# Constant loads and the wait for the projection stores moved across the boundary between the projection and attention phases; bounds dropped from the packed expert-window load

A Trainium2 kernel in raw Bass, reviewed for correctness before it was run.

## The reference

~~~python
import numpy as np
import jax
import jax.numpy as jnp
def _softmax(x, axis=-1):
    return jax.nn.softmax(x, axis=axis)
def _gelu(x):
    return jax.nn.gelu(x, approximate=True)
def _silu(x):
    return jax.nn.silu(x)
def _sigmoid(x):
    return jax.nn.sigmoid(x)
def _layernorm(x, axis=-1, eps=1e-05):
    m = jnp.mean(x, axis=axis, keepdims=True)
    v = jnp.var(x, axis=axis, keepdims=True)
    return (x - m) / jnp.sqrt(v + eps)
def _scatter_add(tgt, idx, src, axis=0):
    return tgt.at[idx].add(src)
def _segment_sum(src, seg, n):
    return jax.ops.segment_sum(src, seg, n)
kernel_name = 'mk_xattn_ffn_d1_seqx_r8_b92c80'
def setup_inputs(seed: int=0):
    np.random.seed(seed)
    _w = jnp.asarray
    def _rec_inputs():
        import jax
        import jax.numpy as jnp
        _rk = jax.random.key(seed)
        x = 7.22e-05 + 1 * jax.random.normal(jax.random.fold_in(_rk, 1), (64, 64, 256), jnp.float32)
        _lenS = 64 - jax.random.randint(jax.random.fold_in(_rk, 7), (64,), 0, max(1, 64 // 4) + 1, jnp.int32)
        _lenS2 = 64 - jax.random.randint(jax.random.fold_in(_rk, 8), (64,), 0, max(1, 64 // 4) + 1, jnp.int32)
        _ctx_2048P = jax.random.normal(jax.random.fold_in(_rk, 11), (64, 16, 256), jnp.float32)
        _ctx_2048c = jax.random.dirichlet(jax.random.fold_in(_rk, 511), 0.3 * jnp.ones((16,), jnp.float32), (64, 64))
        _ctx_2048t = jnp.einsum('bsk,bkd->bsd', _ctx_2048c, _ctx_2048P)
        _ctx_2048t = _ctx_2048t * jax.lax.rsqrt(jnp.mean(jnp.square(_ctx_2048t)) + 1e-12) * 0.953939
        ctx_2048 = 4.13588e-05 + 0.999923 * (_ctx_2048t + 0.3 * jax.random.normal(jax.random.fold_in(_rk, 611), (64, 64, 256), jnp.float32))
        return (x, ctx_2048)
    x, ctx_2048 = _rec_inputs()
    def _L0_xattn_setup():
        import jax, jax.numpy as jnp
        import numpy as np
        import math
        EMBED = 256
        HEADS = 32
        GROUPS = 8
        GROUP_HEADS = HEADS // GROUPS
        HEAD_DIM = EMBED // HEADS
        B, S = (4, 128)
        key = jax.random.key(seed)
        ks = jax.random.split(key, 8)
        sc = 0.02
        return {'q': jax.random.normal(ks[0], (B, S, EMBED), jnp.float32), 'k': jax.random.normal(ks[1], (B, S, EMBED), jnp.float32), 'v': jax.random.normal(ks[2], (B, S, EMBED), jnp.float32), 'Wq': jax.random.normal(ks[3], (EMBED, EMBED), jnp.float32) * sc, 'Wk': jax.random.normal(ks[4], (GROUPS * HEAD_DIM, EMBED), jnp.float32) * sc, 'Wv': jax.random.normal(ks[5], (GROUPS * HEAD_DIM, EMBED), jnp.float32) * sc, 'Wfc': jax.random.normal(ks[6], (EMBED, EMBED), jnp.float32) * sc, 'bfc': jnp.zeros((EMBED,), jnp.float32)}
    _L0_xattn_all = _L0_xattn_setup()
    _L0_xattn_in = {k: v for k, v in _L0_xattn_all.items() if k in ('Wq', 'Wk', 'Wv', 'Wfc', 'bfc')}
    del _L0_xattn_all
    def _L0_ffn_setup():
        import jax, jax.numpy as jnp
        import numpy as np
        from jax import lax
        TOP_K = 2
        N_EXPERTS = 8
        key = jax.random.key(seed)
        ks = jax.random.split(key, 7)
        B, S, H, I, E = (4, 256, 256, 176, N_EXPERTS)
        s_h = 1.0 / np.sqrt(H)
        s_i = 1.0 / np.sqrt(I)
        return {'hidden_states': jax.random.normal(ks[0], (B, S, H), jnp.float32), 'gate_w': jax.random.normal(ks[1], (E, H), jnp.float32) * s_h, 'w1': jax.random.normal(ks[2], (E, H, 2 * I), jnp.float32) * s_h, 'w2': jax.random.normal(ks[3], (E, I, H), jnp.float32) * s_i, 'sw1': jax.random.normal(ks[4], (I, H), jnp.float32) * s_h, 'sw2': jax.random.normal(ks[5], (I, H), jnp.float32) * s_h, 'sw3': jax.random.normal(ks[6], (H, I), jnp.float32) * s_i}
    _L0_ffn_all = _L0_ffn_setup()
    _L0_ffn_in = {k: v for k, v in _L0_ffn_all.items() if k in ('gate_w', 'w1', 'w2', 'sw1', 'sw2', 'sw3')}
    del _L0_ffn_all
    return {'x': x, 'ctx_2048': ctx_2048, 'L0_xattn_Wq': _L0_xattn_in['Wq'], 'L0_xattn_Wk': _L0_xattn_in['Wk'], 'L0_xattn_Wv': _L0_xattn_in['Wv'], 'L0_xattn_Wfc': _L0_xattn_in['Wfc'], 'L0_xattn_bfc': _L0_xattn_in['bfc'], 'L0_ffn_gate_w': _L0_ffn_in['gate_w'], 'L0_ffn_w1': _L0_ffn_in['w1'], 'L0_ffn_w2': _L0_ffn_in['w2'], 'L0_ffn_sw1': _L0_ffn_in['sw1'], 'L0_ffn_sw2': _L0_ffn_in['sw2'], 'L0_ffn_sw3': _L0_ffn_in['sw3']}
def reference(x, ctx_2048, L0_xattn_Wq, L0_xattn_Wk, L0_xattn_Wv, L0_xattn_Wfc, L0_xattn_bfc, L0_ffn_gate_w, L0_ffn_w1, L0_ffn_w2, L0_ffn_sw1, L0_ffn_sw2, L0_ffn_sw3):
    import jax
    import jax.numpy as jnp
    def _L0_xattn_ref(q, k, v, Wq, Wk, Wv, Wfc, bfc):
        import jax, jax.numpy as jnp
        import numpy as np
        import math
        EMBED = 256
        HEADS = 32
        GROUPS = 8
        GROUP_HEADS = HEADS // GROUPS
        HEAD_DIM = EMBED // HEADS
        B, S = (4, 128)
        N, S_, _ = q.shape
        qh = (q @ Wq.T).reshape(N, S_, HEADS, HEAD_DIM).transpose(0, 2, 1, 3)
        kh = (k @ Wk.T).reshape(N, S_, GROUPS, HEAD_DIM).transpose(0, 2, 1, 3)
        vh = (v @ Wv.T).reshape(N, S_, GROUPS, HEAD_DIM).transpose(0, 2, 1, 3)
        kh = jnp.repeat(kh, GROUP_HEADS, axis=1)
        vh = jnp.repeat(vh, GROUP_HEADS, axis=1)
        score = jnp.einsum('bhqd,bhkd->bhqk', qh, kh) / math.sqrt(HEAD_DIM)
        attn = jax.nn.softmax(score, axis=-1)
        out = jnp.einsum('bhqk,bhkd->bhqd', attn, vh)
        out = out.transpose(0, 2, 1, 3).reshape(N, S_, EMBED)
        return out @ Wfc.T + bfc
    def _L0_ffn_ref(hidden_states, gate_w, w1, w2, sw1, sw2, sw3):
        import jax, jax.numpy as jnp
        import numpy as np
        from jax import lax
        TOP_K = 2
        N_EXPERTS = 8
        B, S, H = hidden_states.shape
        x = hidden_states.reshape(-1, H)
        T = x.shape[0]
        logits = jnp.einsum('th,eh->te', x.astype(jnp.float32), gate_w.astype(jnp.float32))
        scores = jax.nn.softmax(logits, axis=-1)
        topk_w, topk_idx = lax.top_k(scores, TOP_K)
        topk_w = topk_w / (topk_w.sum(-1, keepdims=True) + 1e-20)
        topk_w = topk_w.astype(hidden_states.dtype)
        cw = jnp.zeros((T, N_EXPERTS), hidden_states.dtype).at[jnp.arange(T)[:, None], topk_idx].add(topk_w)
        def body(acc, ew):
            w1e, w2e, cwe = ew
            h = x @ w1e
            g, u = jnp.split(h, 2, axis=-1)
            y = jax.nn.silu(g) * u @ w2e
            return (acc + cwe[:, None] * y, None)
        moe, _ = lax.scan(body, jnp.zeros_like(x), (w1, w2, cw.T))
        moe = moe.reshape(B, S, H)
        shared = jnp.einsum('bsi,hi->bsh', jax.nn.silu(jnp.einsum('bsh,ih->bsi', hidden_states, sw1)) * jnp.einsum('bsh,ih->bsi', hidden_states, sw2), sw3)
        return moe + shared
    x = x + _L0_xattn_ref(_layernorm(x, axis=-1), ctx_2048, ctx_2048, L0_xattn_Wq, L0_xattn_Wk, L0_xattn_Wv, L0_xattn_Wfc, L0_xattn_bfc)
    x = x + _L0_ffn_ref(_layernorm(x, axis=-1), L0_ffn_gate_w, L0_ffn_w1, L0_ffn_w2, L0_ffn_sw1, L0_ffn_sw2, L0_ffn_sw3)
    return x
_drawn_inputs = setup_inputs
def setup_inputs(seed=0):
    import zlib
    import numpy as np
    out = dict(_drawn_inputs(seed))
    spreads = {'L0_xattn_bfc': (0.0, 0.1)}
    factors = {'L0_xattn_Wq': 4.81, 'L0_xattn_Wk': 5.024}
    for name, (base, spread) in spreads.items():
        noise = np.random.default_rng([zlib.crc32(name.encode()), seed]).standard_normal(out[name].shape)
        drawn = base * np.exp(spread * noise) if base else spread * noise
        out[name] = jnp.asarray(drawn.astype(out[name].dtype))
    for name, factor in factors.items():
        out[name] = (out[name] * factor).astype(out[name].dtype)
    return out
~~~

## The kernel before

This version passed the check below.

Parts that the change does not touch are left out, as marked.

~~~python
import math
from contextlib import ExitStack
import concourse.bass as bass
from concourse import mybir
F32 = mybir.dt.float32
BF16 = mybir.dt.bfloat16
I32 = mybir.dt.int32
U32 = mybir.dt.uint32
ALU = mybir.AluOpType
ACT = mybir.ActivationFunctionType
AX = mybir.AxisListType
P = 128
BATCH, SEQ, EMBED = 64, 64, 256
TOKENS = BATCH * SEQ
TILES = TOKENS // P
HALVES = EMBED // P
HEADS, GROUPS, HEAD_DIM = 32, 8, 8
KV = GROUPS * HEAD_DIM
CHUNK_TILES = 4
CHUNK = CHUNK_TILES * P
CHUNKS = TOKENS // CHUNK
RUN = CHUNK_TILES * SEQ
SCALE = 1.0 / math.sqrt(HEAD_DIM)
EPS = 1e-5
Q_PART = (0, 0, 0, 1, 1, 2)
K_PART = (0, 1, 2, 0, 1, 0)
UNITS = 4
HP = HEADS // 2
EXPERTS, INNER, TOP_K = 8, 176, 2
INNER_B = INNER - P
def run_slots(eng, total, first, period, slot):
    turns = (total - first) // period
    while turns > 0 and first + turns * period > total - 1:
        turns -= 1
    if turns < 2:
        return 0
    for s in range(first):
        slot(s, 0)
    if turns > 0:
        with eng.Fori(0, turns) as r:
            for i in range(period):
                slot(first + i, r)
    return first + turns * period
def held(eng, value):
    return value if isinstance(value, int) else eng.to_reg(value)
class Sizes:
    pass
def load_operands(sp, io, keep, c, b):
    q_op, k_op, qkv_in = keep.q_op, keep.k_op, keep.qkv_in
    for a in range(2):
        for n in range(len(Q_PART)):
            rows = slice(64 * a + HEAD_DIM * n, 64 * a + HEAD_DIM * (n + 1))
            sp.dma_start(k_op[b][rows, :, a, :],
                         io.k_dram[K_PART[n] * KV:(K_PART[n] + 1) * KV, bass.ds(c, 1),
                                   a * RUN:(a + 1) * RUN]
                         .rearrange("(g d) c n -> d g (c n)", d=HEAD_DIM)).then_inc(qkv_in[b], 16)
            sp.dma_start(q_op[b][rows, :, :],
                         io.q_dram[Q_PART[n] * EMBED:(Q_PART[n] + 1) * EMBED, bass.ds(c, 1),
                                   a * RUN:(a + 1) * RUN]
                         .rearrange("(h d) c n -> d h (c n)", d=HEAD_DIM)).then_inc(qkv_in[b], 16)
def project_phase(nc, ctx0, io, keep):
    with ExitStack() as ctx:
        def sb(name, shape, dt):
            return ctx.enter_context(nc.sbuf_tensor(name, shape, dt))
        def psum(name, shape, dt):
            return ctx.enter_context(nc.psum_tensor(name, shape, dt))
        def sem(name):
            return ctx.enter_context(nc.semaphore(name))
# ... lines 69 to 81 left out
        k_parts = sb("k_parts", [KV, 2, 3, CHUNK], BF16)
        k_rest = sb("k_rest", [KV, CHUNK], F32)
        v_t = sb("v_t", [P, 2, CHUNK], F32)
        xt_ps = [psum(f"xt_ps{i}", [P, CHUNK], F32) for i in range(HALVES)]
        q_ps = [psum(f"q_ps{i}", [P, CHUNK], F32) for i in range(HALVES)]
        kv_ps = psum("kv_ps", [P, CHUNK], F32)
        v_ps = psum("v_ps", [P, CHUNK_TILES, KV], F32)
        weights_in = sem("weights_in")
        x_in, ctx_in = [sem(f"x_in{b}") for b in range(2)], [sem(f"ctx_in{b}") for b in range(2)]
        stats_done, stats_ready, eps_added, rstd_ready, half_set = (
            sem("stats_done"), sem("stats_ready"), sem("eps_added"), sem("rstd_ready"), sem("half_set"))
        xn_ready, xt_done, xt_ready = sem("xn_ready"), sem("xt_done"), sem("xt_ready")
        q_done, kv_done, vt_done = sem("q_done"), sem("kv_done"), sem("vt_done")
        q1_ready, q_rest_ready, q2_ready, q3_ready = (
            sem("q1_ready"), sem("q_rest_ready"), sem("q2_ready"), sem("q3_ready"))
        k1_ready, k_rest_ready, k2_ready, k3_ready = (
            sem("k1_ready"), sem("k_rest_ready"), sem("k2_ready"), sem("k3_ready"))
        v_t_ready, v_ready = sem("v_t_ready"), sem("v_ready")
        blocks_set, bias_added = sem("blocks_set"), sem("bias_added")
        zeros_set = sem("zeros_set")
        stored = [sem(f"stored{b}") for b in range(2)]
        STORED = 2 * 16
        block = ctx.enter_context(nc.Block())
        @block.sync
        def _(sp):
            def load_x(k, c, b):
                if k >= 2:
                    sp.wait_ge(stats_ready, CHUNK_TILES * (c - 1))
                sp.dma_start(x_sb[:, bass.ds(c * CHUNK_TILES, CHUNK_TILES), :],
                             io.x[bass.ds(c * CHUNK, CHUNK), :].rearrange("(i p) f -> p i f", p=P)
                             ).then_inc(x_in[b], 16)
            def load_context(k, c, b):
                if k >= 2:
                    sp.wait_ge(kv_done, c - 1)
                sp.dma_start(ctx_t[:, b], io.ctx_t[bass.ds(c * P, P)]).then_inc(ctx_in[b], 16)
            def store(c, b):
                sp.wait_ge(q3_ready, HALVES * (c + 1))
                sp.dma_start(io.q_dram[:, bass.ds(c, 1)].rearrange("(t p) c n -> p t (c n)", p=P),
                             q_parts[:, b].rearrange("p t h n -> p (t h) n")).then_inc(stored[b], 16)
                sp.wait_ge(k3_ready, c + 1)
                sp.dma_start(io.k_dram[:, bass.ds(c, 1)].rearrange("(t p) c n -> p t (c n)", p=KV),
                             k_parts[:, b]).then_inc(stored[b], 16)
            def slot(k, r):
                s = k + 2 * r
                if k == 0:
                    load_x(0, 0, 0)
                if k <= CHUNKS - 2:
                    load_x(k + 1, s + 1, (k + 1) % 2)
                if k == 0:
                    sp.dma_start(ident[:], io.ident).then_inc(weights_in, 16)
                    sp.dma_start(wq[:], io.wq).then_inc(weights_in, 16)
                if k >= 3:
                    if k == CHUNKS - 1:
                        sp.wait_ge(stored[(k - 3) % 2], STORED * ((k - 3) // 2))
                    store(s - 3, (k - 3) % 2)
                if k <= CHUNKS - 1:
                    load_context(k, s, k % 2)
                if k == 0:
                    sp.dma_start(wkv[:], io.wkv).then_inc(weights_in, 16)
                    sp.dma_start(bias_sb[:], io.bias.partition_broadcast(P)).then_inc(weights_in, 16)
                    sp.dma_start(blank_rows[:], io.blank_rows).then_inc(weights_in, 16)
                if k == CHUNKS - 1:
                    sp.wait_ge(zeros_set, 4)
                    load_operands(sp, io, keep, 0, 0)
            for s in range(run_slots(sp, CHUNKS, 3, 2, slot), CHUNKS + 3):
                slot(s, 0)
            for b in range(2):
                sp.wait_ge(stored[b], STORED * (CHUNKS // 2))
        @block.gpsimd
        def _(pool):
            nc.gpsimd.memset(minus_half[:], -0.5).then_inc(half_set, 1)
            pool.wait_ge(half_set, 1)
            def reciprocal_deviation(c):
                b = c % 2
                pool.wait_ge(stats_ready, CHUNK_TILES * (c + 1))
                if c >= 2:
                    pool.wait_ge(xn_ready, CHUNK_TILES * (c - 1))
                nc.gpsimd.tensor_scalar(var_eps[:, b], mean_var[:, b, :, 1], EPS, None, ALU.add
                                        ).then_inc(eps_added, 1)
                pool.wait_ge(eps_added, c + 1)
                nc.gpsimd.tensor_tensor(rstd[:, b], var_eps[:, b], minus_half[:], ALU.pow
                                        ).then_inc(rstd_ready, 1)
            def add_bias(c):
                pool.wait_ge(xn_ready, CHUNK_TILES * (c + 1))
                tiles = slice(c * CHUNK_TILES, (c + 1) * CHUNK_TILES)
                nc.gpsimd.tensor_tensor(x_sb[:, tiles, :], x_sb[:, tiles, :],
                                        bias_sb[:].unsqueeze(1).to_broadcast([P, CHUNK_TILES, EMBED]), ALU.add
                                        ).then_inc(bias_added, 1)
            for c in range(CHUNKS + 2):
# ... lines 171 to 178 left out
                if c == len(keep.zeroed):
                    pool.wait_ge(zeros_set, c)
                    pool.wait_ge(bias_added, c - 1)
                    for a in range(2):
                        if a == 1:
                            pool.wait_ge(blocks_set, len(keep.v_op))
                        rows = slice(a * SEQ, (a + 1) * SEQ)
                        for v_op in keep.v_op:
                            ones = v_op[rows, :, :, 16 * a + 8:16 * a + 16].rearrange("p i g d -> p (i g) d")
# ... lines 188 to 192 left out
        def _(dve):
            def moments(k, c, b, turn):
                dve.wait_ge(x_in[b], 16 * (turn + 1))
                for i in range(CHUNK_TILES):
                    nc.vector.bn_stats(stats[:, b, i, :], x_sb[:, bass.ds(c * CHUNK_TILES + i, 1), :]
                                       ).then_inc(stats_done, 1)
                for i in range(CHUNK_TILES):
# ... lines 200 to 203 left out
            def normalise(k, c, b):
# ... lines 205 to 207 left out
                for i in range(CHUNK_TILES):
                    nc.vector.tensor_scalar(xn[:, b, i, :], x_sb[:, bass.ds(c * CHUNK_TILES + i, 1), :],
                                            mean_var[:, b, i, 0:1], rstd[:, b, i:i + 1],
                                            ALU.subtract, ALU.mult).then_inc(xn_ready, 1)
# ... lines 212 to 230 left out
            def keep_values(c):
                dve.wait_ge(vt_done, c + 1)
                nc.vector.tensor_copy(keep.v_all[:, bass.ds(c * CHUNK_TILES, CHUNK_TILES), :], v_ps[:]
                                      ).then_inc(v_ready, 1)
            def slot(k, r):
# ... lines 236 to 249 left out
        def _(act):
# ... lines 251 to 259 left out
            def split_large(k, c, b, turn):
                if k >= 2:
                    act.wait_ge(stored[b], STORED * turn)
                for h in range(HALVES):
                    act.wait_ge(q_done, HALVES * c + h + 1)
# ... lines 265 to 324 left out
            def slot(k, r):
                s = k + 2 * r
                if k <= CHUNKS - 1:
                    transpose_x(k, s, k % 2)
                if 1 <= k <= CHUNKS:
                    project(k - 1, s - 1, (k - 1) % 2, (k - 1) // 2 + r)
                if k >= 2:
                    transpose_v(k - 2, s - 2, k % 2)
            for s in range(run_slots(pe, CHUNKS, 3, 2, slot), CHUNKS + 2):
                slot(s, 0)
def attention_phase(nc, ctx0, io, keep):
    with ExitStack() as ctx:
        def sb(name, shape, dt):
            return ctx.enter_context(nc.sbuf_tensor(name, shape, dt))
        def psum(name, shape, dt):
            return ctx.enter_context(nc.psum_tensor(name, shape, dt))
        def sem(name):
            return ctx.enter_context(nc.semaphore(name))
        x_sb, ident = keep.x_sb, keep.ident
        q_op, k_op = keep.q_op, keep.k_op
        v_op, qkv_in, v_placed = keep.v_op, keep.qkv_in, sem("v_placed")
        w_out = sb("w_out", [P, 2, EMBED], F32)
        select = sb("select", [SEQ, HP, P], BF16)
        ident_b = sb("ident_b", [P, P], BF16)
        row_max = sb("row_max", [P, 2, 2 * HP], F32)
        minus_max = sb("minus_max", [P, 2, 2, 2 * HP], BF16)
        max_t = sb("max_t", [SEQ, 2, P], BF16)
        probs = sb("probs", [P, UNITS, 512], F32)
        pv_sb = sb("pv_sb", [P, 512], F32)
        recip = sb("recip", [P, 2 * HP], F32)
        heads_out = sb("heads_out", [P, 2, P], F32)
        heads_t = sb("heads_t", [P, 2, 2, SEQ], F32)
        score_ps = [psum(f"score_ps{b}", [P, 512], F32) for b in range(2)]
        shift_ps = [psum(f"shift_ps{b}", [P, 512], F32) for b in range(2)]
        pv_ps = psum("pv_ps", [P, 512], F32)
        nat_ps = psum("nat_ps", [P, 512], F32)
        misc_ps = psum("misc_ps", [P, 512], F32)
        max_ps = misc_ps[:].bitcast(BF16)[0:SEQ, 0:P]
        back_ps = misc_ps[:, 0:2 * P]
        out_ps = psum("out_ps", [P, EMBED], F32)
        xn_all = keep.xn_all
        moments = sb("a_moments", [P, 2, 6], F32)
        mean_var = sb("a_mean_var", [P, 2, 2], F32)
        var_eps, rstd = sb("a_var_eps", [P, 2], F32), sb("a_rstd", [P, 2], F32)
        minus_half = sb("a_minus_half", [P, 1], F32)
        centred = sb("centred", [P, 2, EMBED], F32)
        consts_in, identb_ready = sem("consts_in"), sem("identb_ready")
        half_set, moments_done, mean_ready, eps_ready = (
            sem("a_half_set"), sem("a_moments_done"), sem("a_mean_ready"), sem("a_eps_ready"))
        rstd_ready, centred_ready, xn_ready = sem("a_rstd_ready"), sem("a_centred_ready"), sem("a_xn_ready")
        scores_done, max_ready, hi_ready, minus_ready = (
            sem("scores_done"), sem("max_ready"), sem("hi_ready"), sem("minus_ready"))
        max_t_done, max_t_ready = sem("max_t_done"), sem("max_t_ready")
        shifted_done, probs_ready = sem("shifted_done"), sem("probs_ready")
        pv_done, pv_ready = sem("pv_done"), sem("pv_ready")
        nat_done, recip_ready, heads_ready = sem("nat_done"), sem("recip_ready"), sem("heads_ready")
        back_done, heads_t_ready = sem("back_done"), sem("heads_t_ready")
        out_done, x_ready = sem("out_done"), sem("x_ready")
        LOADS = 2 * (2 * len(Q_PART))
        PERIOD = 2 * CHUNK_TILES
        block = ctx.enter_context(nc.Block())
        @block.sync
        def _(sp):
            sp.dma_start(select[:], io.select).then_inc(consts_in, 16)
            sp.dma_start(w_out[:], io.wfc).then_inc(consts_in, 16)
            load_operands(sp, io, keep, 1, 1)
            sp.wait_ge(keep.blank_set, 1)
            for src, dst in keep.prefetch:
                sp.dma_start(dst, src).then_inc(keep.prefetched, 16)
            with sp.Fori(1, CHUNKS // 2) as r:
                for b in range(2):
                    sp.wait_ge(pv_done, CHUNK_TILES * (2 * r + b - 1))
                    load_operands(sp, io, keep, 2 * r + b, b)
            sp.wait_ge(keep.prefetched, 16 * len(keep.prefetch))
        @block.gpsimd
        def _(pool):
            nc.gpsimd.memset(minus_half[:], -0.5).then_inc(half_set, 1)
            pool.wait_ge(half_set, 1)
            def normalise(k, r):
                p, b = k + 2 * r, k % 2
                now, before = held(pool, p + 1), held(pool, p - 1)
                pool.wait_ge(half_set, 1)
                pool.wait_ge(mean_ready, now)
                if k >= 2:
                    pool.wait_ge(xn_ready, before)
                nc.gpsimd.tensor_scalar(var_eps[:, b:b + 1], mean_var[:, b, 1:2], EPS, None, ALU.add
                                        ).then_inc(eps_ready, 1)
                nc.gpsimd.tensor_tensor(centred[:, b:b + 1, :], x_sb[:, bass.ds(p, 1), :],
                                        mean_var[:, b:b + 1, 0:1].to_broadcast([P, 1, EMBED]), ALU.subtract
                                        ).then_inc(centred_ready, 1)
# ... lines 415 to 422 left out
                pool.wait_ge(centred_ready, now)
                nc.gpsimd.tensor_tensor(xn_all[:, bass.ds(p, 1), 0:EMBED], centred[:, b:b + 1, :],
                                        rstd[:, b:b + 1].unsqueeze(2).to_broadcast([P, 1, EMBED]), ALU.mult
                                        ).then_inc(xn_ready, 1)
# ... lines 427 to 429 left out
        def _(pe):
            pe.wait_ge(consts_in, 32)
            pe.wait_ge(identb_ready, 1)
            def scores(k, p, us, kc, turn):
                b, i = kc
# ... lines 435 to 446 left out
            def transpose_max(k, p):
                tile, before = held(pe, p + 1), held(pe, p - 1)
                pe.wait_ge(identb_ready, 1)
                pe.wait_ge(minus_ready, tile)
                if k >= 2:
# ... lines 452 to 454 left out
            def shifted(k, p, u, kc):
# ... lines 456 to 460 left out
                for g in (2 * u, 2 * u + 1):
# ... lines 462 to 465 left out
                    for j in range(2):
                        last = nc.tensor.matmul(out[:, j * P:(j + 1) * P], select[:, 2 * g + j, :],
                                                max_t[:, k % 2, :], start=False, stop=(j == 1))
                last.then_inc(shifted_done, 1)
# ... lines 470 to 498 left out
            def project_out(k, p):
# ... lines 500 to 502 left out
                for jj in range(2):
                    last = nc.tensor.matmul(out_ps[:], heads_t[:, jj].rearrange("p a q -> p (a q)"),
                                            w_out[:, jj], start=(jj == 0), stop=(jj == 1))
                last.then_inc(out_done, 1)
            def slot(k, r):
# ... lines 508 to 574 left out
        def _(dve):
            dve.wait_ge(consts_in, 32)
            nc.vector.tensor_copy(ident_b[:], ident[:]).then_inc(identb_ready, 1)
            def place_values(k, c, b, used):
                if k >= CHUNK_TILES:
                    dve.wait_ge(pv_done, used)
                tiles = bass.ds(c * CHUNK_TILES, CHUNK_TILES)
                for a in range(2):
                    rows = slice(a * SEQ, (a + 1) * SEQ)
                    last = nc.vector.tensor_copy(
                        v_op[b][rows, :, :, 16 * a:16 * a + 8],
                        keep.v_all[rows, tiles, :].rearrange("p i (g d) -> p i g d", g=GROUPS))
                last.then_inc(v_placed, 1)
            def maxima(k, p, us):
                for u in us:
# ... lines 590 to 592 left out
                    nc.vector.reduce_max(row_max[:, k % 2, 8 * u:8 * u + 8],
                                         score_ps[u % 2][:].rearrange("p (n t) -> p n t", t=SEQ), AX.X
                                         ).then_inc(max_ready, 1)
            def negate_maxima(k, p):
# ... lines 597 to 610 left out
            def normalise(k, p):
# ... lines 612 to 619 left out
                nc.vector.tensor_tensor(
                    heads_out[:].rearrange("p a (n d) -> p n a d", d=HEAD_DIM),
                    nat_ps[:].rearrange("p (n a m) -> p n a m", a=2, m=16)[:, :, :, 0:8],
                    recip[:].rearrange("p (n a) -> p n a", a=2).unsqueeze(3).to_broadcast([P, HP, 2, HEAD_DIM]),
                    ALU.mult).then_inc(heads_ready, 1)
            def add_residual(k, p):
                dve.wait_ge(out_done, p + 1)
                nc.vector.tensor_tensor(x_sb[:, bass.ds(p, 1), :], out_ps[:].unsqueeze(1),
                                        x_sb[:, bass.ds(p, 1), :], ALU.add).then_inc(x_ready, 1)
            def take_moments(k, p):
                dve.wait_ge(x_ready, p + 1)
                if k >= 2:
                    dve.wait_ge(mean_ready, p - 1)
                nc.vector.bn_stats(moments[:, k % 2], x_sb[:, bass.ds(p, 1), :]).then_inc(moments_done, 1)
            def take_mean(k, p):
                now, before = held(dve, p + 1), held(dve, p - 1)
                dve.wait_ge(identb_ready, 1)
                dve.wait_ge(moments_done, now)
                if k >= 2:
# ... lines 639 to 665 left out
MAX_TILES = TOKENS * TOP_K // P + EXPERTS - 1
SHARED = EXPERTS
WINDOW, WINDOW_FIRST = 7, 4
WINDOWS = len(range(WINDOW_FIRST, MAX_TILES - WINDOW + 1, 4))
ROW = EMBED + 1
WAYS = 4
EARLY = 8
SHARED_FIRST = 24
def routing_phase(nc, ctx0, io, keep):
    with ExitStack() as ctx:
        def sb(name, shape, dt):
            return ctx.enter_context(nc.sbuf_tensor(name, shape, dt))
        def psum(name, shape, dt):
            return ctx.enter_context(nc.psum_tensor(name, shape, dt))
        def sem(name):
            return ctx.enter_context(nc.semaphore(name))
        x_sb, ident, xn_all = keep.x_sb, keep.ident, keep.xn_all
        NE = TILES * EXPERTS
# ... lines 684 to 694 left out
        PAD = TILES // 2
# ... lines 696 to 712 left out
        step, exp_done, mask_ready, ranked = sem("r_step"), sem("r_exp_done"), sem("r_mask_ready"), sem("r_ranked")
        block = ctx.enter_context(nc.Block())
        @block.sync
        def _(sp):
# ... lines 717 to 720 left out
        def _(pool):
# ... lines 722 to 729 left out
            for t in range(EARLY):
                nc.gpsimd.indirect_dma_start(
                    io.sorted_x, bass.IndirectOffsetOnAxis(ap=keep.row[:, 0, t:t + 1], axis=0),
                    xn_all[:, t, :], None).then_inc(keep.sorted_in, 16)
        @block.scalar
# ... lines 735 to 799 left out
        def _(dve):
            def copy_logits(c):
                dve.wait_ge(logit_done, c + 1)
                nc.vector.tensor_copy(logits[:, bass.ds(c * CHUNK_TILES, CHUNK_TILES), :], logit_ps[:]
                                      ).then_inc(logit_ready, 1)
            for c in range(CHUNKS):
# ... lines 806 to 843 left out
            LEFT = EXPERTS // 2
# ... lines 845 to 870 left out
            then(nc.vector.tensor_copy(keep.tile_expert[:], of_tile_sum[:]))
            then(nc.vector.tensor_copy(window_sum[:], of_tile_sum[:, WINDOW_FIRST:MAX_TILES - WINDOW + 1:4]))
            for n in range(1, WINDOW):
                then(nc.vector.scalar_tensor_tensor(
                    window_sum[:], of_tile_sum[:, WINDOW_FIRST + n:MAX_TILES - WINDOW + 1 + n:4],
                    float(EXPERTS ** n), window_sum[:], ALU.mult, ALU.add))
            then(nc.vector.tensor_copy(keep.windows[:], window_sum[:]))
def ffn_phase(nc, ctx0, io, keep):
    with ExitStack() as ctx:
        def sb(name, shape, dt):
            return ctx.enter_context(nc.sbuf_tensor(name, shape, dt))
        def psum(name, shape, dt):
            return ctx.enter_context(nc.psum_tensor(name, shape, dt))
        def sem(name):
            return ctx.enter_context(nc.semaphore(name))
# ... lines 886 to 905 left out
        GROUP = 4
# ... lines 907 to 909 left out
        ITEMS = TILES + MAX_TILES
        COMBINE_LAG = 4
        EXPERT_END = SHARED_FIRST + MAX_TILES
# ... lines 913 to 916 left out
        def pipeline(eng, stages, ahead=None, straight=None):
# ... lines 918 to 938 left out
            for s in range(ITEMS, ITEMS + lag):
                slot(s, 0)
        block = ctx.enter_context(nc.Block())
        @block.sync
        def _(sp):
            def load(k, r):
# ... lines 945 to 950 left out
                if is_sorted(k):
                    if k == SHARED_FIRST:
                        sp.wait_ge(sorted_in, 16 * TOP_K * TILES)
                    sp.dma_start(x_in[way][:], io.sorted_x[bass.ds((k - SHARED_FIRST + WAYS * r) * P, P), :]
                                 ).then_inc(x_loaded[way], 16)
                else:
                    sp.dma_start(x_in[way][:, 0:EMBED].unsqueeze(1), xn_all[:, bass.ds(tile_of(k, r), 1), 0:EMBED]
                                 ).then_inc(x_loaded[way], 16)
            pipeline(sp, [load])
# ... lines 960 to 965 left out
        def _(pool):
            for n in range(TOP_K):
# ... lines 968 to 972 left out
                for t in range(EARLY if n == 0 else 0, TILES):
                    nc.gpsimd.indirect_dma_start(
                        io.sorted_x, bass.IndirectOffsetOnAxis(ap=keep.row[:, n, t:t + 1], axis=0),
                        xn_all[:, t, :], None).then_inc(sorted_in, 16)
            def scatter(k, r):
                if is_sorted(k):
# ... lines 979 to 981 left out
                    nc.gpsimd.indirect_dma_start(
                        io.token_y, bass.IndirectOffsetOnAxis(ap=y_rows[k % WAYS][:], axis=0),
                        y_sb[k % WAYS][:], None).then_inc(y_stored[k % WAYS], 16)
            pipeline(pool, [scatter])
            for way in range(WAYS):
                pool.wait_ge(y_stored[way], 16 * len(range(way, MAX_TILES, WAYS)))
            for g in range(TILES // GROUP):
                tiles = slice(g * GROUP, (g + 1) * GROUP)
                pool.dma_start(chosen[:, tiles].rearrange("p t n f -> p t (n f)"),
                               io.token_y[0:TOP_K * TOKENS, :].rearrange("(t p n) f -> p t (n f)", p=P, n=TOP_K)
                               [:, tiles, :]).then_inc(returned[g], 16)
        @block.tensor
        def _(pe):
            def transpose_x(k, r):
                b, way = k % 2, k % WAYS
                pe.wait_ge(x_loaded[way], 16 * (k // WAYS + 1 + r))
                if k >= 2:
                    pe.wait_ge(xt_ready, k + WAYS * r - 1)
                for h in range(HALVES):
                    last = nc.tensor.transpose(xt_ps[b][:, h], x_in[way][:, h * P:(h + 1) * P], ident[:])
                last.then_inc(xt_done, 1)
            experts = {}
            def find_experts(k, r, slots):
                window = None if slots == 1 else pe.value_load(
                    keep.windows[0:1, bass.ds(r, 1)], min_val=0, max_val=EXPERTS ** WINDOW - 1)
                for n, item in enumerate(range(k - 3, k + slots - 1)):
                    if not is_sorted(item):
                        experts[item] = slice(SHARED, SHARED + 1)
                    elif window is not None:
                        experts[item] = bass.ds(pe.snap((window >> (3 * n)) & (EXPERTS - 1),
                                                        min_val=0, max_val=EXPERTS - 1), 1)
                    elif slots == 1 and r == 0 and item not in fresh:
                        fresh.add(item)
                        experts[item] = bass.ds(pe.value_load(
                            keep.tile_expert[0:1, item - SHARED_FIRST:item - SHARED_FIRST + 1],
                            min_val=0, max_val=EXPERTS - 1), 1)
            fresh = set()
            def up(k, r):
                b, e = k % 2, experts[k]
                pe.wait_ge(xt_ready, k + WAYS * r + 1)
                if k >= 2:
                    pe.wait_ge(act_ready, k + WAYS * r - 1)
                for h in range(HALVES):
                    last = nc.tensor.matmul(up_ps[b][:], x_t[b][:, h], w_up[:, h, e, :],
                                            start=(h == 0), stop=(h == HALVES - 1))
# ... lines 1027 to 1067 left out
        def _(dve):
# ... lines 1069 to 1086 left out
            def output(k, r):
# ... lines 1088 to 1091 left out
                else:
                    t = bass.ds(tile_of(k, r), 1)
                    nc.vector.tensor_tensor(x_sb[:, t, :], y_ps[b][:].unsqueeze(1), x_sb[:, t, :], ALU.add
                                            ).then_inc(y_ready, 1)
# ... lines 1096 to 1118 left out
def cross_attention_experts(nc, io):
    with ExitStack() as ctx:
        def sb(scope, name, shape, dt):
            return scope.enter_context(nc.sbuf_tensor(name, shape, dt))
        def scratch(name, shape, dt):
            return nc.dram_tensor(name, shape, dt, kind="Internal").ap()
        io.q_dram = scratch("q_dram", [3 * EMBED, CHUNKS, CHUNK], BF16)
        io.k_dram = scratch("k_dram", [3 * KV, CHUNKS, CHUNK], BF16)
        io.sorted_x = scratch("sorted_x", [MAX_TILES * P, ROW], F32)
        io.token_y = scratch("token_y", [TOP_K * TOKENS + WAYS * P, EMBED], F32)
        keep = Sizes()
        keep.x_sb = sb(ctx, "x_sb", [P, TILES, EMBED], F32)
        keep.ident = sb(ctx, "ident", [P, P], F32)
        keep.xn_all = sb(ctx, "xn_all", [P, TILES, ROW], F32)
        keep.gate = sb(ctx, "gate", [P, HALVES, EXPERTS], F32)
        keep.before = sb(ctx, "before", [P, P], BF16)
        keep.expert_iota = sb(ctx, "expert_iota", [P, EXPERTS], F32)
        keep.tile_iota = sb(ctx, "tile_iota", [1, MAX_TILES], F32)
        keep.token_rows = sb(ctx, "token_rows", [P, TOP_K, TILES], I32)
        keep.prefetched = ctx.enter_context(nc.semaphore("prefetched"))
        with ExitStack() as attention:
            keep.bias_sb = sb(attention, "bias_sb", [P, EMBED], F32)
            keep.q_op = [sb(attention, f"q_op{b}", [P, HEADS, RUN], BF16) for b in range(2)]
            keep.k_op = [sb(attention, f"k_op{b}", [P, GROUPS, 2, RUN], BF16) for b in range(2)]
            keep.v_op = [sb(attention, f"v_op{b}", [P, CHUNK_TILES, GROUPS, 32], F32) for b in range(2)]
            keep.v_all = sb(attention, "v_all", [P, TILES, KV], F32)
            keep.qkv_in = [ctx.enter_context(nc.semaphore(f"qkv_in{b}")) for b in range(2)]
            keep.blank = sb(attention, "blank", [P, WAYS, ROW], F32)
            keep.blank_set = ctx.enter_context(nc.semaphore("blank_set"))
            keep.zeroed = [op[:].rearrange("p h n -> p (h n)") for op in keep.q_op]
            keep.zeroed += [op[:].rearrange("p g a n -> p (g a n)") for op in keep.k_op]
            keep.zeroed += [op[:].rearrange("p i g m -> p (i g m)").bitcast(BF16) for op in keep.v_op]
            keep.zeroed.append(keep.blank[:].rearrange("p w f -> p (w f)").bitcast(BF16))
            keep.prefetch = [(io.gate, keep.gate[:]), (io.before, keep.before[:]),
                             (io.expert_iota, keep.expert_iota[:]), (io.tile_iota, keep.tile_iota[:]),
                             (io.token_rows, keep.token_rows[:])]
            for t in range(0, MAX_TILES, WAYS):
                n = min(WAYS, MAX_TILES - t)
                keep.prefetch.append((keep.blank[:, 0:n, :],
                                      io.sorted_x[t * P:(t + n) * P, :].rearrange("(t p) f -> p t f", p=P)))
            project_phase(nc, ctx, io, keep)
            attention_phase(nc, ctx, io, keep)
        keep.w_up = sb(ctx, "w_up", [P, HALVES, EXPERTS + 1, 2 * INNER], F32)
        keep.w_down = sb(ctx, "w_down", [P, EXPERTS + 1, EMBED], F32)
        keep.w_down_b = sb(ctx, "w_down_b", [INNER_B, EXPERTS + 1, EMBED], F32)
        keep.row = sb(ctx, "row", [P, TOP_K, TILES], I32)
        keep.weight = sb(ctx, "weight", [P, TOP_K, TILES], F32)
        keep.windows = sb(ctx, "windows", [1, WINDOWS], I32)
        keep.tile_expert = sb(ctx, "tile_expert", [1, MAX_TILES], I32)
        keep.rows_set = ctx.enter_context(nc.semaphore("rows_set"))
        keep.sorted_in = ctx.enter_context(nc.semaphore("sorted_in"))
        routing_phase(nc, ctx, io, keep)
        ffn_phase(nc, ctx, io, keep)
def kernel(**inputs):
# ... lines 1173 to 1178 left out
    def at(name):
        return _np.asarray(inputs[name])
    pairs = (CHUNKS, CHUNK_TILES, 2, SEQ, HALVES, P)
    w1 = at("L0_ffn_w1").reshape(EXPERTS, HALVES, P, 2 * INNER).transpose(2, 1, 0, 3)
    shared_up = rows_first(_np.concatenate([at("L0_ffn_sw1"), at("L0_ffn_sw2")]), 2 * INNER)
    w_down = _np.concatenate([at("L0_ffn_w2"), at("L0_ffn_sw3").T[None]]).transpose(1, 0, 2)
    token = _np.arange(P)
    row = _np.arange(SEQ)
    select = _np.zeros((SEQ, HP, 2, SEQ), _np.uint16)
    select[row, (row % 32) // 2, row % 2] = 0x3F80
    arrays = {
        "in_x": at("x").reshape(TOKENS, EMBED),
# ... lines 1191 to 1200 left out
        "in_ident": _np.eye(P, dtype=_np.float32),
        "in_select": select.reshape(SEQ, HP, P),
        "in_before": _np.where(token[:, None] < token[None], 0x3F80, 0).astype(_np.uint16),
        "in_expert_iota": _np.tile(_np.arange(EXPERTS, dtype=_np.float32), (P, 1)),
# ... lines 1205 to 1212 left out
    for name in arrays:
        arrays[name] = a = _np.ascontiguousarray(arrays[name])
        access[name] = nc.dram_tensor(name, a.shape, _mybir.dt.from_np(a.dtype), kind="ExternalInput").ap()
    io.x, io.ctx_t, io.wq, io.wkv = access["in_x"], access["in_ctx_t"], access["in_wq"], access["in_wkv"]
    io.wfc, io.bias, io.gate = access["in_wfc"], access["in_bias"], access["in_gate"]
    io.w_up, io.w_down, io.w_down_b = access["in_w_up"], access["in_w_down"], access["in_w_down_b"]
    io.ident, io.select, io.before = access["in_ident"], access["in_select"].bitcast(BF16), access["in_before"].bitcast(BF16)
    io.token_rows, io.blank_rows = access["in_token_rows"], access["in_blank_rows"]
    io.expert_iota, io.tile_iota = access["in_expert_iota"], access["in_tile_iota"]
    io.out = nc.dram_tensor("out", (TOKENS, EMBED), F32, kind="ExternalOutput").ap()
    cross_attention_experts(nc, io)
    r = _run(nc, [arrays], core_ids=[0])
    return r.results[0]["out"].reshape(BATCH, SEQ, EMBED)
~~~

## The change

The change shortens the seam between projection and attention. `select` and `w_out` become tensors kept across both phases and are loaded in projection slot `CHUNKS - 1`. The wait for the final `q_dram`/`k_dram` stores moves from the end of the projection block into the sync queue of attention, just before the operand loads that need those stores, so the other engines start attention earlier. In the expert phase the packed window word is loaded without declared bounds, because each 3-bit field is masked and bounded when it is snapped.

~~~diff
--- before.py
+++ after.py
@@ -42,8 +42,9 @@
                 slot(first + i, r)
     return first + turns * period
 def held(eng, value):
     return value if isinstance(value, int) else eng.to_reg(value)
+STORED = 2 * 16
 class Sizes:
     pass
 def load_operands(sp, io, keep, c, b):
     q_op, k_op, qkv_in = keep.q_op, keep.k_op, keep.qkv_in
@@ -98,10 +99,9 @@
             sem("k1_ready"), sem("k_rest_ready"), sem("k2_ready"), sem("k3_ready"))
         v_t_ready, v_ready = sem("v_t_ready"), sem("v_ready")
         blocks_set, bias_added = sem("blocks_set"), sem("bias_added")
         zeros_set = sem("zeros_set")
-        stored = [sem(f"stored{b}") for b in range(2)]
-        STORED = 2 * 16
+        stored = keep.stored
         block = ctx.enter_context(nc.Block())
         @block.sync
         def _(sp):
             def load_x(k, c, b):
@@ -140,14 +140,15 @@
                     sp.dma_start(wkv[:], io.wkv).then_inc(weights_in, 16)
                     sp.dma_start(bias_sb[:], io.bias.partition_broadcast(P)).then_inc(weights_in, 16)
                     sp.dma_start(blank_rows[:], io.blank_rows).then_inc(weights_in, 16)
                 if k == CHUNKS - 1:
+                    sp.dma_start(keep.select[:], io.select).then_inc(keep.consts_in, 16)
+                    sp.dma_start(keep.w_out[:], io.wfc).then_inc(keep.consts_in, 16)
+                if k == CHUNKS - 1:
                     sp.wait_ge(zeros_set, 4)
                     load_operands(sp, io, keep, 0, 0)
             for s in range(run_slots(sp, CHUNKS, 3, 2, slot), CHUNKS + 3):
                 slot(s, 0)
-            for b in range(2):
-                sp.wait_ge(stored[b], STORED * (CHUNKS // 2))
         @block.gpsimd
         def _(pool):
             nc.gpsimd.memset(minus_half[:], -0.5).then_inc(half_set, 1)
             pool.wait_ge(half_set, 1)
@@ -341,11 +342,10 @@
         def sem(name):
             return ctx.enter_context(nc.semaphore(name))
         x_sb, ident = keep.x_sb, keep.ident
         q_op, k_op = keep.q_op, keep.k_op
+        w_out, select = keep.w_out, keep.select
         v_op, qkv_in, v_placed = keep.v_op, keep.qkv_in, sem("v_placed")
-        w_out = sb("w_out", [P, 2, EMBED], F32)
-        select = sb("select", [SEQ, HP, P], BF16)
         ident_b = sb("ident_b", [P, P], BF16)
         row_max = sb("row_max", [P, 2, 2 * HP], F32)
         minus_max = sb("minus_max", [P, 2, 2, 2 * HP], BF16)
         max_t = sb("max_t", [SEQ, 2, P], BF16)
@@ -367,9 +367,9 @@
         mean_var = sb("a_mean_var", [P, 2, 2], F32)
         var_eps, rstd = sb("a_var_eps", [P, 2], F32), sb("a_rstd", [P, 2], F32)
         minus_half = sb("a_minus_half", [P, 1], F32)
         centred = sb("centred", [P, 2, EMBED], F32)
-        consts_in, identb_ready = sem("consts_in"), sem("identb_ready")
+        consts_in, identb_ready = keep.consts_in, sem("identb_ready")
         half_set, moments_done, mean_ready, eps_ready = (
             sem("a_half_set"), sem("a_moments_done"), sem("a_mean_ready"), sem("a_eps_ready"))
         rstd_ready, centred_ready, xn_ready = sem("a_rstd_ready"), sem("a_centred_ready"), sem("a_xn_ready")
         scores_done, max_ready, hi_ready, minus_ready = (
@@ -384,11 +384,11 @@
         PERIOD = 2 * CHUNK_TILES
         block = ctx.enter_context(nc.Block())
         @block.sync
         def _(sp):
-            sp.dma_start(select[:], io.select).then_inc(consts_in, 16)
-            sp.dma_start(w_out[:], io.wfc).then_inc(consts_in, 16)
+            sp.wait_ge(keep.stored[1], STORED * (CHUNKS // 2))
             load_operands(sp, io, keep, 1, 1)
+            sp.wait_ge(keep.stored[0], STORED * (CHUNKS // 2))
             sp.wait_ge(keep.blank_set, 1)
             for src, dst in keep.prefetch:
                 sp.dma_start(dst, src).then_inc(keep.prefetched, 16)
             with sp.Fori(1, CHUNKS // 2) as r:
@@ -1002,9 +1002,9 @@
                 last.then_inc(xt_done, 1)
             experts = {}
             def find_experts(k, r, slots):
                 window = None if slots == 1 else pe.value_load(
-                    keep.windows[0:1, bass.ds(r, 1)], min_val=0, max_val=EXPERTS ** WINDOW - 1)
+                    keep.windows[0:1, bass.ds(r, 1)])
                 for n, item in enumerate(range(k - 3, k + slots - 1)):
                     if not is_sorted(item):
                         experts[item] = slice(SHARED, SHARED + 1)
                     elif window is not None:
@@ -1140,8 +1140,12 @@
             keep.bias_sb = sb(attention, "bias_sb", [P, EMBED], F32)
             keep.q_op = [sb(attention, f"q_op{b}", [P, HEADS, RUN], BF16) for b in range(2)]
             keep.k_op = [sb(attention, f"k_op{b}", [P, GROUPS, 2, RUN], BF16) for b in range(2)]
             keep.v_op = [sb(attention, f"v_op{b}", [P, CHUNK_TILES, GROUPS, 32], F32) for b in range(2)]
+            keep.select = sb(attention, "select", [SEQ, HP, P], BF16)
+            keep.w_out = sb(attention, "w_out", [P, HALVES, EMBED], F32)
+            keep.consts_in = ctx.enter_context(nc.semaphore("consts_in"))
+            keep.stored = [ctx.enter_context(nc.semaphore(f"stored{b}")) for b in range(2)]
             keep.v_all = sb(attention, "v_all", [P, TILES, KV], F32)
             keep.qkv_in = [ctx.enter_context(nc.semaphore(f"qkv_in{b}")) for b in range(2)]
             keep.blank = sb(attention, "blank", [P, WAYS, ROW], F32)
             keep.blank_set = ctx.enter_context(nc.semaphore("blank_set"))
~~~

## The check

The check is the build for the chip, then a run in the instruction-level simulator with its race detector on. The run must end, and the outputs must be finite and agree with the reference within bounds. The ways it can end:

A. it passes
B. a data race: two accesses to the same memory (SBUF, PSUM or DRAM) that nothing orders, a PSUM bank conflict among them
C. a semaphore race: a wait that different increments can meet, or an increment or clear that is not ordered with a wait and can change what the wait sees
D. deadlock or hang: instructions wait on each other for ever, whether the build finds the cycle, the simulator stops, or the run times out
E. NaN or inf turns up in an output or on the way
F. wrong values: finite, but they differ from the reference by more than the check allows
G. a read of memory that was never written or still holds another tile's data, or an access out of bounds
H. the build refuses the kernel: no space, an operand or instruction that the hardware rules do not allow, or a check of the builder such as low-precision accumulation
I. the chip stops the program with an error

## The review, before the run

**Store semaphores.** `CHUNKS` is 8 and each chunk issues two stores of 16 on `stored[c % 2]`. Each semaphore therefore ends at 4 × 32 = 128, which equals `STORED * (CHUNKS // 2)`. The new waits ask for the final total, so only the full set of increments can meet them. The Trainium skill (DMA: Bandwidth & Descriptors) says only the complete count proves the data landed. The semaphores are now entered on the kernel's own stack, so releasing the projection semaphores does not touch them. `qkv_in` already carried in-flight DMA increments over this boundary.

**DRAM reads after the stores.**
- Chunk 0 is loaded inside projection after `sp.wait_ge(stored[(k - 3) % 2], STORED * ((k - 3) // 2))`. At k = 7 that is `stored[0] >= 64`, so chunks 0 and 2 have landed and chunk 4 is not yet issued.
- Chunk 1 is loaded after `sp.wait_ge(keep.stored[1], ...)`.
- Stores of chunk 6 write other columns of the scratch.
- Both waits precede the `Fori` that loads chunks 2 to 7.

**SBUF reuse under the stores still in flight.** This place deserves the least trust. The last stores read `q_parts` and `k_parts`, which are released when projection exits. Only SP waits for those stores in attention. Pool starts with `memset(minus_half)`, and DVE writes `ident_b` after `consts_in`, which no longer implies anything about the stores. An attention tensor placed over either source would be a race.

The attention scratch, per partition:

| Tensors | Bytes |
|---|---|
| `ident_b`, `row_max`, `minus_max`, `max_t` | 1280 |
| `probs` | 8192 |
| `pv_sb` | 2048 |
| `recip`, `heads_out`, `heads_t` | 2176 |
| statistics | about 84 |
| `centred` | 2048 |
| Total | about 15.8 KB |

On the projection side, `wq` (2048), `wkv` (1024), double-buffered `ctx_t` (8192), `xn` (8192) and the transposed x (at least 4096) come to about 23.5 KB. `k_parts` is declared after the omitted lines. `q_parts` most likely sits with `q_rest` at their end, in the same pattern as `k_parts`, `k_rest`. With stack placement, attention then covers only dead tensors, such as weights, context and normalised x. Moving `w_out` and `select` out also removed 6 KB from the attention scratch. The declaration order of `q_parts` is not visible, so some doubt stays. Routing and later phases follow SP's waits and the block barrier.

**Constants.** `select` and `w_out` are issued only at `k == CHUNKS - 1`. `run_slots` gives turns = 2 and returns 7, so slot 7 runs once, in straight code. `consts_in` reaches 32, matching the waits of PE and DVE. The new tensors have their own storage through both phases. Shapes are unchanged, since `HALVES` is 2.

**Zeroing and prefetch.** `load_operands(1, 1)` still follows the zeroing, through the block boundary and `zeros_set >= 4`. Prefetch still waits for `blank_set`.

**Deadlock.** Ahead of the `Fori` in attention, SP waits only for DMAs it has already issued and for `blank_set` from the earlier block. No cycle is added.

**Space.** Kept tensors are about 67 KB. Attention-scope tensors are about 77 KB, including the new 6 KB. Projection scratch is at most about 57 KB. The sum is about 200.5 thousand bytes. The Trainium skill (SBUF — State Buffer) gives about 208 KiB usable, so it fits. Three more long-lived semaphores are a small addition.

**Window load.** `keep.windows` holds base-8 packed values below 2^21, which are exact in fp32 and nonnegative. `(window >> (3 * n)) & (EXPERTS - 1)` gives the same field without declared bounds, and `snap` still bounds the dynamic index to 0..7. The remaining risk is a builder that demands a range for the shift. Nothing shown indicates one.

**Numerics.** No arithmetic changes.

Chances: A 79%, B 10%, C 2%, D 1%, E 1%, F 1%, G 1%, H 4%, I 1%.

Forecast: A

## The result

The version passed the check.

## An earlier try

An earlier version of this change deadlocked:

~~~text
DeadlockException: Deadlock detected!
simulate(): machine quiescent with 24 timeline(s) still parked — deadlock:
  core 0 I-1159: parked on SemWait { wait: SyncWait { sync_type: semaphore, id: 140, ant_name: Some("a_mean_ready"), wait_mode: sem_ge_imm, wait_value: Some(1), wait_reg: None }, receive_overhead_ns: 35 }
  core 0 I-1160: parked on DeviceAcquire { device: Engine { engine: Pool, component: WAIT_STAGE }, role: OTHER, parts: DeviceParts { mask: 65535, mode: 0 } }
  core 0 I-1162: parked on DeviceAcquire { device: Engine { engine: Pool, component: WAIT_STAGE }, role: OTHER, parts: DeviceParts { mask: 65535, mode: 0 } }
  core 0 I-1272: parked on SemWait { wait: SyncWait { sync_type: semaphore, id: 101, ant_name: Some("consts_in"), wait_mode: sem_ge_imm, wait_value: Some(32), wait_reg: None }, receive_overhead_ns: 12 }
  core 0 I-2712: parked on SemWait { wait: SyncWait { sync_type: semaphore, id: 151, ant_name: Some("shifted_done"), wait_mode: sem_ge_imm, wait_value: Some(1), wait_reg: None }, receive_overhead_ns: 8 }
  core 0 I-2714: parked on DeviceAcquire { device: Engine { engine: Activation, component: WAIT_STAGE }, role: OTHER, parts: DeviceParts { mask: 65535, mode: 0 } }
[cut]
~~~

From that version to this one:

~~~diff
--- before.py
+++ after.py
@@ -134,19 +134,19 @@
                     if k == CHUNKS - 1:
                         sp.wait_ge(stored[(k - 3) % 2], STORED * ((k - 3) // 2))
                     store(s - 3, (k - 3) % 2)
                 if k <= CHUNKS - 1:
                     load_context(k, s, k % 2)
                 if k == 0:
                     sp.dma_start(wkv[:], io.wkv).then_inc(weights_in, 16)
                     sp.dma_start(bias_sb[:], io.bias.partition_broadcast(P)).then_inc(weights_in, 16)
                     sp.dma_start(blank_rows[:], io.blank_rows).then_inc(weights_in, 16)
-                if k == CHUNKS - 2:
+                if k == CHUNKS - 1:
                     sp.dma_start(keep.select[:], io.select).then_inc(keep.consts_in, 16)
                     sp.dma_start(keep.w_out[:], io.wfc).then_inc(keep.consts_in, 16)
                 if k == CHUNKS - 1:
                     sp.wait_ge(zeros_set, 4)
                     load_operands(sp, io, keep, 0, 0)
             for s in range(run_slots(sp, CHUNKS, 3, 2, slot), CHUNKS + 3):
                 slot(s, 0)
         @block.gpsimd
         def _(pool):
~~~

## Which parts matter

Each of these was run through the same check:

- the change without its part at lines 102 to 144 (from `stored = [sem(f"stored{b}") for b in range(2)]`) of the kernel before: was refused by the build ("AssertionError: semaphore name "stored0" already allocated /   line 1225, in kernel: cross_attention_experts(nc, io) /   line 1161, in cross_attention_experts: project_phase(nc, ctx, io, keep)")
- the change without its part at lines 345 to 371 (from `v_op, qkv_in, v_placed = keep.v_op, keep.qkv_in, sem("v_placed")`) of the kernel before: was refused by the build ("ValueError: Tensor name 'w_out' already used (TensorDebugInfo(tensor_name='w_out', format='NHC', shape=VecI64([128, 2, 256]))) /   line 1228, in kernel: cross_attention_experts(nc, io) /   line 1165, in cross_attention_experts: attention_phase(nc, ctx, io, keep)")
- the change without its part at lines 388 to 391 (from `sp.dma_start(select[:], io.select).then_inc(consts_in, 16)`) of the kernel before: failed with a data race ("RaceCondition: Single-core race (core 0) / READ(select) without proper synchronization with prior op WRITE(select) that updates consts_in to 48, but this READ only waited on consts_in >= 32. The prior op is SDMA packets on HWDGE queue of SP (qSPDynamicHW) engines 0,1,2,3,4,5,6,7,8,9,10,11,12,13,14,15 (#63 on engine 0). / Prior Instruction I-957 :  SP DMACopy out=[dt.bfloat16@select_set:[[2048, 64], [1, 2048]]] in=[dt.bfloat16@in_select_set:[[2048, 64], [1, 2048]]] queue=qSPDynamicHW mode=Copy oob_is_err=True cce_op=AluOpType.bypass single_packet=False an")

## Why

**Constant loads.** `select` and `w_out` are issued inside `slot`, whose `k` is tested in Python while the kernel is built. For SP, `run_slots(sp, CHUNKS, 3, 2, slot)` gives turns = (8 − 3) // 2 = 2. It emits `k` = 0, 1, 2, then a loop body with `k` = 3 and 4 executed twice, and returns 7. The tail `range(7, 11)` emits `k` = 7 to 10. Slots 5 and 6 are handled as `k` = 3 and 4 on the loop's second trip, so `k` is never 5 or 6.

`if k == CHUNKS - 1:` is therefore true once, in straight code. It issues two DMAs of 16 on `keep.consts_in`, for a total of 32. Nothing else increments that semaphore, so `pe.wait_ge(consts_in, 32)` and the DVE wait of the same value need both loads in full.

**The earlier try.** It tested `k == CHUNKS - 2`, which is 6, so the two `dma_start` calls were never emitted. In code order, SP's projection program comes first and holds no increment of `consts_in`. The attention block follows, where PE and DVE begin with waits for 32 that nothing can meet. The log shows `consts_in` parked at `wait_value: Some(32)`. The waits on `a_mean_ready` and `shifted_done` are downstream: the mean comes from DVE and the shifted scores from PE, both behind their `consts_in` wait. Only the slot number changed between that try and this version.

**Too many increments.** With the old attention-side loads left in, four DMAs share the semaphore: 16 and 32 in projection, then `select` again at 48 and `w_out` at 64. A reader that waited for 32 does not wait for the second write of `select`. The race report says this: "updates consts_in to 48, but this READ only waited on consts_in >= 32".

**Scratch in DRAM.** Each chunk puts `STORED` = 32 on `stored[c % 2]`, so four chunks bring each semaphore to 128, the value of `STORED * (CHUNKS // 2)`. `load_operands(sp, io, keep, 1, 1)` reads chunk 1 after `sp.wait_ge(keep.stored[1], ...)`. The loop that loads chunks 2 to 7 comes after the wait on `stored[0]` as well. Chunk 0 is read in projection after `stored[0]` has reached 64, which covers chunks 0 and 2. The order of the two waits was not varied in a run.

**Lifetimes.** `keep.stored` and `keep.consts_in` are entered on the kernel's outer stack, because increments or waits now cross the phase boundary. `select` and `w_out` belong to the attention stack, which covers both phases. The two build refusals only show duplicate names ("stored0" and 'w_out') when a half of the move is missing. They say nothing about ordering.

**What is not settled.** The last stores may still read `q_parts` and `k_parts` after projection has released them, while only SP waits for them. The race detector reported no conflict, but the addresses are not shown, so placement remains the likely reason rather than a proven one. The run without the attention-side part also dropped the two `stored` waits. It stopped at the race on `select`, so it does not show what those waits alone prevent. The unbounded `value_load` passed as part of the whole; it was not run alone. By the code, the packed value stays below 8^7 = 2^21 and each field is masked with `EXPERTS - 1`.

## On a chip

The simulator pass does not show how long the last stores run into attention on a chip, nor whether the shorter seam saves time there; nothing shown measures either. The DRAM ordering itself should carry over, since the waits ask for the full totals and the Trainium skill (DMA: Bandwidth & Descriptors) says the full increment means the data has landed. The reuse of released SBUF under those stores rests on the allocator's placement, which the code shown does not reveal.

## The review in hindsight

The forecast was right. The deciding step was "`run_slots` gives turns = 2 and returns 7, so slot 7 runs once, in straight code", followed by "`consts_in` reaches 32". The earlier try failed at exactly that count: its condition named a `k` that the unrolling never emits. The run with the old loads left in failed from the other side, at 48 against a wait for 32.

The store accounting also holds: 128 on each semaphore, and the wait on `stored[1]` ahead of the load of chunk 1.

The review put its least trust in the SBUF that the last stores still read. It argued placement from sizes and said that `q_parts` "most likely sits with `q_rest`". It kept that as a doubt and gave a race 10%, which is fair: the pass agrees with the guess but does not show the addresses.

## What to carry to other kernels

When a DMA is moved into a slot function that is partly unrolled and partly looped, list the values of the slot index that are really emitted; a condition that no emitted value meets silently drops the instruction, and a wait that needs its increment hangs. Then count the increments, loop trips included: where one wait is meant to cover all the loads on a semaphore, their total must equal the value waited for, since a leftover second load makes the same wait too weak. When a final wait moves past a phase boundary, check which engines still wait and what may be placed over the memory that the DMAs are using.
